# A change to a kernel

A Trainium2 kernel in raw Bass. Each change is traced through the code before it is run; then its result is given, and at the end why.

## The inputs

From the reference program:

~~~python
kernel_name = 'mk_flamingo_gated_d1_seqx_r4_cf50c5'
~~~

The reference program's inputs, by name, type and shape:

~~~text
x: float32 [8, 256, 512]
ctx_2048: float32 [8, 256, 512]
g_xattn: float32 [1]
g_ffn: float32 [1]
L0_xattn_Wq: float32 [512, 512]
L0_xattn_Wk: float32 [128, 512]
L0_xattn_Wv: float32 [128, 512]
L0_xattn_Wfc: float32 [512, 512]
L0_xattn_bfc: float32 [512]
L0_ffn_router_weight: float32 [8, 512]
L0_ffn_sh_gate: float32 [2048, 512]
L0_ffn_sh_up: float32 [2048, 512]
L0_ffn_sh_down: float32 [512, 2048]
L0_ffn_r_gate: float32 [256, 512]
L0_ffn_r_up: float32 [256, 512]
L0_ffn_r_down: float32 [512, 256]
~~~

## The kernel

This version passes the check below. Parts that the changes do not touch are left out, as marked.

~~~python
import numpy as np
import concourse.bass as bass
from concourse import mybir
from contextlib import ExitStack
B, S, D = 8, 256, 512
HEADS, GROUPS, DH = 32, 8, 16
SHARED, ROUTED, EXPERTS = 2048, 256, 8
P = 128
T = B * S
DC = D // P
BLOCK = 2 * S
BLOCKS = T // BLOCK
TILES = BLOCK // P
HC = P // DH
CHUNKS = HEADS // HC
STEPS = 2 * CHUNKS
RH = HEADS // GROUPS
KV = GROUPS * DH
UNITS = 8
# ... lines 20 to 23 left out
VW = 32
SC = 256
SECTIONS = (SHARED + ROUTED) // SC
IC = SC // P
GUW = DC * SC
SECW = 2 * GUW + IC * D
EPS = 1e-5
def build(nc, x, ctxT, wq, wk, wv, wfc, bfc, g_x, g_f, w_ffn, w_r, out):
# ... lines 32 to 35 left out
    with ExitStack() as ctx:
        def sem(name):
            return ctx.enter_context(nc.semaphore(name))
        def sb(name, shape, dt=f32, where=ctx):
            return where.enter_context(nc.sbuf_tensor(name, shape, dt))
# ... lines 41 to 45 left out
        mv = sb("mv", [P, 2, T // P, 2])
        rstd = sb("rstd", [P, 2, T // P])
        nmr = sb("nmr", [P, 2, T // P])
        power = sb("power", [P, T // P])
        stats = sb("stats", [P, T // P, 6])
        xn = sb("xn", [P, 4, D])
        wr_raw = sb("wr_raw", [P, DC * EXPERTS])
        wr = sb("wr", [P, DC, 32])
        att = ExitStack()
        wq_h = sb("wq_h", [P, DC, D], f32r, att)
        wq_l = sb("wq_l", [P, DC, D], f32r, att)
        wkv_h = sb("wkv_h", [P, 2, DC, KV], f32r, att)
        wkv_l = sb("wkv_l", [P, 2, DC, KV], f32r, att)
        xnT_h = sb("xnT_h", [P, DC, BLOCK], f32r, att)
        xnT_l = sb("xnT_l", [P, DC, BLOCK], f32r, att)
# ... lines 61 to 77 stand in the diff
        tbias = sb("tbias", [P, D], f32, att)
# ... lines 79 to 101 stand in the diff
        hid = sb("hid", [P, IC, BLOCK])
        logT = sb("logT", [P, BLOCK])
        top = sb("top", [P, T // P, EXPERTS])
        comb = sb("comb", [P, 4, T // P])
        bank = [ctx.enter_context(nc.psum_tensor(f"bank{i}", [P, 512], f32)) for i in range(8)]
        SMB, STB, OTB, TPB, PJ = bank[0:2], bank[2:4], bank[4], bank[5], bank[6:8]
# ... lines 108 to 111 left out
        q_wr = [sem(f"q_wr{c}") for c in range(CHUNKS)]
        k_wr = sem("k_wr")
        q_rd = [sem(f"q_rd{c}") for c in range(CHUNKS)]
# ... lines 115 to 122 left out
        xn_ok, x_tr, x_hi, x_lo, xb_ok = sem("xn_ok"), sem("x_tr"), sem("x_hi"), sem("x_lo"), sem("xb_ok")
        q_pr, q_hi, q_lo = sem("q_pr"), sem("q_hi"), sem("q_lo")
        k_pr, k_hi, k_lo = sem("k_pr"), sem("k_hi"), sem("k_lo")
        v_cp, vt_tr, vt_cp = sem("v_cp"), sem("vt_tr"), sem("vt_cp")
        f_mm, f_add, ln2_one, ln2_ok = sem("f_mm"), sem("f_add"), sem("ln2_one"), sem("ln2_ok")
        sm_full, max_ok = sem("sm_full"), sem("max_ok")
        mt_tr, mt_cp = sem("mt_tr"), sem("mt_cp")
        st_full, exp_ok, pv_ok = sem("st_full"), sem("exp_ok"), sem("pv_ok")
        ob_ok, rden_ok, norm_ok, at_ok, a_hi, a_lo = (sem("ob_ok"), sem("rden_ok"), sem("norm_ok"), sem("at_ok"),
                                                      sem("a_hi"), sem("a_lo"))
        w_hi2, w_split, rs2_ok, nm2_ok = sem("w_hi2"), sem("w_split"), sem("rs2_ok"), sem("nm2_ok")
        xn2_ok, x2_tr, x2_hi, x2_lo = sem("xn2_ok"), sem("x2_tr"), sem("x2_hi"), sem("x2_lo")
        gu_full, silu_ok, hid_ok, h_hi, h_lo = sem("gu_full"), sem("silu_ok"), sem("hid_ok"), sem("h_hi"), sem("h_lo")
# ... lines 136 to 141 stand in the diff
            with eng.Fori(1, BLOCKS - 1) as t:
                body(t, False, False)
            body(BLOCKS - 1, False, True)
        def sections(eng, body):
            body(0, 0)
            with eng.Fori(0, (SECTIONS - 3) // 2) as i:
                body(2 * i + 1, 1)
                body(2 * i + 2, 0)
            body(SECTIONS - 2, 1)
            body(SECTIONS - 1, 0)
        @block.sync
        def _(sp):
# ... lines 154 to 159 left out
            def write_q_high(tb, oc):
                sp.wait_ge(q_hi, CHUNKS * tb + oc + 1)
                sp.dma_start(q_scr[0, tb, oc, :, :], r(qx_h[:, oc % 2, :])).then_inc(q_wr[oc], 16)
            def write_q_low(tb, oc):
                sp.wait_ge(q_lo, CHUNKS * tb + oc + 1)
                sp.dma_start(q_scr[1, tb, oc, :, :], r(qx_l[:, oc % 2, :])).then_inc(q_wr[oc], 16)
            def read_q(tb, bb, c, n, fresh):
                if not fresh:
                    sp.wait_ge(st_full, UNITS * n)
                sp.wait_ge(q_wr[c], 32 * (tb + 1))
                for row, part in ((0, 0), (DH, 0), (2 * DH, 1)):
                    src = q_scr[part, tb, c, :, bb * S:(bb + 1) * S].rearrange("(h d) q -> d h q", d=DH)
                    sp.dma_start(r(q_st[row:row + DH, c, :, :]), src).then_inc(q_rd[c], 16)
            def write_k(tb):
                sp.wait_ge(k_hi, tb + 1)
                sp.wait_ge(k_lo, tb + 1)
                sp.dma_start(k_scr[0, tb, :, :], r(kx_h[:, :])).then_inc(k_wr, 16)
                sp.dma_start(k_scr[1, tb, :, :], r(kx_l[:, :])).then_inc(k_wr, 16)
            def read_k(tb, bb):
                sp.wait_ge(k_wr, 32 * (tb + 1))
                for row, part in ((0, 0), (DH, 1), (2 * DH, 0)):
                    src = k_scr[part, tb, :, bb * S:(bb + 1) * S].rearrange("(g d) s -> d g s", d=DH)
                    sp.dma_start(r(k_st[row:row + DH, bb, :, :]), src).then_inc(k_rd[bb], 16)
            def put_max(n, slot):
                sp.wait_ge(mt_cp, n + 1)
                for qt in range(2):
                    sp.dma_start(r(q_st[MROW:MROW + 1, slot, :, qt * P:(qt + 1) * P]),
                                 r(mT[qt * HC:(qt + 1) * HC, :])).then_inc(m_rd, 16)
# ... lines 188 to 202 left out
            sp.dma_start(wfc_raw[:, :], wfc).then_inc(in_wfc, 16)
# ... lines 204 to 212 left out
            def body(t, first, last):
                for s in range(STEPS):
                    n = STEPS * t + s
                    if s == 0:
                        if not first:
                            sp.wait_ge(st_full, UNITS * n)
# ... lines 219 to 248 left out
                    elif s == 0:
                        sp.wait_ge(q_lo, CHUNKS * BLOCKS)
                        sp.wait_ge(k_lo, BLOCKS)
                        sp.wait_ge(v_cp, BLOCKS)
                        for sc in range(2):
                            sp.dma_start(w_raw[:, sc, :], w_ffn[sc, :, :]).then_inc(in_w[sc], 16)
            blocks(sp, body)
            def section(sc, par):
                if isinstance(sc, int) and sc + 2 >= SECTIONS:
                    return
                sp.wait_ge(w_split, sc + 1)
                sp.dma_start(w_raw[:, par, :], w_ffn[sc + 2, :, :]).then_inc(in_w[par], 16)
# ... lines 261 to 271 left out
        def _(pool):
# ... lines 273 to 287 left out
            for lot, (a, b) in enumerate(((0, TILES), (TILES, T // P))):
                pool.wait_ge(bn_two, b)
                root(0, a, b)
                pool.wait_ge(var_ok, lot + 1)
                g.tensor_tensor(rstd[:, 0, a:b], rstd[:, 0, a:b], power[:, 0:b - a], ALU.pow).then_inc(rs_ok, 1)
# ... lines 293 to 309 left out
            def split_w(sc, par):
                pool.wait_ge(in_w[par], 8 * (sc - par) + 16)
                if isinstance(sc, int) and sc == 0:
                    pool.wait_ge(q_lo, CHUNKS * BLOCKS)
                    pool.wait_ge(v_cp, BLOCKS)
                if isinstance(sc, int) and sc == 1:
                    pool.wait_ge(f_add, TILES * BLOCKS)
                    pool.wait_ge(a_lo, STEPS * BLOCKS)
                if not isinstance(sc, int) or sc >= 2:
                    pool.wait_ge(y_full, TILES * BLOCKS * (sc - 1))
                pool.sem_inc(passed)
                g.tensor_copy(w_h[par][:, :], w_raw[:, par, :]).then_inc(w_hi2, 1)
                pool.wait_ge(w_hi2, sc + 1)
# ... lines 323 to 326 left out
            for lot, (a, b) in enumerate(((0, 12), (12, 16))):
                pool.wait_ge(ln2_ok, b)
                root(1, a, b)
                pool.wait_ge(var_ok, lot + 3)
                g.tensor_tensor(rstd[:, 1, a:b], rstd[:, 1, a:b], power[:, 0:b - a], ALU.pow).then_inc(rs2_ok, 1)
# ... lines 332 to 337 left out
        def _(act):
            def copy(out, in_):
                return nc.scalar.activation(out, in_, ACT.Copy)
            def normalise(lot, i, slot):
                tile = xa[:, bass.ds(i, 1), :].rearrange("p a d -> p (a d)")
                return nc.scalar.activation(xn[:, slot, :], tile, ACT.Identity,
                                            bias=nmr[:, lot, bass.ds(i, 1)], scale=rstd[:, lot, bass.ds(i, 1)])
            def xn_tile(tb, j):
                if not (isinstance(tb, int) and tb == 0):
                    act.wait_ge(x_tr, TILES * (tb - 1) + j + 1)
                normalise(0, TILES * tb + j, j).then_inc(xn_ok, 1)
            def cx_high(tb, c):
# ... lines 350 to 352 left out
                copy(cx_h[:, c % 2, :], cx_raw[:, c % 2, :]).then_inc(cx_hi, 1)
            def x_high(tb, j):
                act.wait_ge(x_tr, TILES * tb + j + 1)
                if not (isinstance(tb, int) and tb == 0):
                    act.wait_ge(q_pr, CHUNKS * tb)
                copy(xnT_h[:, :, j * P:(j + 1) * P], PJ[j % 2][:, :].rearrange("p (c q) -> p c q", c=DC)).then_inc(x_hi, 1)
            def q_high(tb, oc):
                act.wait_ge(q_pr, CHUNKS * tb + oc + 1)
                if isinstance(tb, int) and tb == 0:
                    if oc >= 2:
                        act.wait_ge(q_wr[oc - 2], 32)
                else:
                    act.wait_ge(q_wr[(oc + 2) % 4], 32 * (tb + 1) if oc >= 2 else 32 * tb)
                copy(qx_h[:, oc % 2, :], PJ[(oc + 1) % 2][:, :]).then_inc(q_hi, 1)
            def k_high(tb):
# ... lines 368 to 370 left out
                copy(kx_h[:, :], PJ[0][:, :]).then_inc(k_hi, 1)
            def v_copy(tb):
# ... lines 373 to 375 left out
                copy(vT[:, :], PJ[1][:, :]).then_inc(v_cp, 1)
            def vt_copy(tb, bb):
                act.wait_ge(vt_tr, 2 * tb + bb + 1)
                if not (isinstance(tb, int) and tb == 0):
                    act.wait_ge(pv_ok, 4 * (STEPS * (tb - 1) + CHUNKS * (bb + 1)))
                copy(vals[:, bb, :, :, 0:DH],
                     PJ[(bb + 1) % 2][:, 0:S].rearrange("p (k g d) -> p k g d", k=S // P, g=GROUPS)).then_inc(vt_cp, 1)
            act.wait_ge(in_wkv, 32)
            copy(wkv_h[:, :, :, :].rearrange("p a c n -> p (a c n)"), wkv_raw).then_inc(w_hi, 1)
# ... lines 385 to 394 left out
            copy(wq_h[:, :, :].rearrange("p c n -> p (c n)"), wq_raw).then_inc(w_hi, 1)
# ... lines 396 to 405 left out
            copy(wfc_h[:, :, :].rearrange("p c n -> p (c n)"), wfc_raw[:, :]).then_inc(w_hi, 1)
            q_high(0, 2)
            q_high(0, 3)
            vt_copy(0, 0)
            act.wait_ge(nm_ok, 2)
            act.wait_ge(wfc_ok, 1)
            act.wait_ge(wq_ok, 1)
# ... lines 413 to 421 stand in the diff
                    n = STEPS * t + s
                    for u in range(UNITS):
                        p = u // 2
                        act.wait_ge(st_full, UNITS * n + u + 1)
                        if u % 2 == 0 and not (first and s == 0):
                            act.wait_ge(pv_ok, 4 * (n - 1) + p + 1)
                        nc.scalar.activation(probs[:, p, 2 * (u % 2):2 * (u % 2) + 2, :],
                                             STB[u % 2][:, :].rearrange("p (r q) -> p r q", r=2),
                                             ACT.Exp, scale=float(DH) ** -0.5).then_inc(exp_ok, 1)
                        if u == 4 and not (first and s == 0):
# ... lines 432 to 437 stand in the diff
                            xn_tile(nx, u)
                        if s == 0 and u in (2, 4):
                            x_high(nx, u // 2 - 1)
                        if s == 1 and u in (1, 3):
# ... lines 442 to 457 left out
                            q_high(nx, 2)
                        if s == 7 and u == 4:
                            q_high(nx, 3)
                        if s == 7 and u == 6:
# ... lines 462 to 477 stand in the diff
                    act.wait_ge(top_ok, T // P)
                    act.wait_ge(comb_ok, 1)
# ... lines 480 to 497 stand in the diff
                            act.wait_ge(y_full, TILES * (k - 1))
                        copy(hT_h[:, b % 2, ic, :], hid[:, ic, :]).then_inc(h_hi, 1)
            sections(act, section)
        @block.vector
        def _(dve):
            v = nc.vector
            def low(out, psum, high):
                return v.tensor_tensor(out, psum, high.bitcast(f32), ALU.subtract)
            def aggregate(lot, i, done):
                v.bn_aggr(mv[:, lot, i, :], stats[:, i, :]).then_inc(done, 1)
            def x_low(tb, j):
                dve.wait_ge(x_hi, TILES * tb + j + 1)
                sl = slice(j * P, (j + 1) * P)
                low(xnT_l[:, :, sl], PJ[j % 2][:, :].rearrange("p (c q) -> p c q", c=DC), xnT_h[:, :, sl]).then_inc(x_lo, 1)
            def q_low(tb, oc):
                dve.wait_ge(q_hi, CHUNKS * tb + oc + 1)
                low(qx_l[:, oc % 2, :], PJ[(oc + 1) % 2][:, :], qx_h[:, oc % 2, :]).then_inc(q_lo, 1)
            def k_low(tb):
                dve.wait_ge(k_hi, tb + 1)
                low(kx_l[:, :], PJ[0][:, :], kx_h[:, :]).then_inc(k_lo, 1)
            def maximum(n, u, par):
                qt, g2, half = u // 2 % 2, u // 4, u % 2
                dve.wait_ge(sm_full, UNITS * n + u + 1)
# ... lines 521 to 523 left out
                v.tensor_reduce(mcol[:, par, at:at + 2], SMB[u % 2][:, :].rearrange("p (r k) -> p r k", r=2),
                                AX.X, ALU.max).then_inc(max_ok, 1)
            def m_copy(n):
# ... lines 527 to 529 left out
                v.tensor_scalar(mT[:, :], TPB[0:16, 0:P], -1.0, None, ALU.mult).then_inc(mt_cp, 1)
            def tile_of(f):
                return xa[:, bass.ds(f, 1), :].rearrange("p a d -> p (a d)")
            def f_sum(t, bb, qt):
                f = TILES * t + 2 * bb + qt
                dve.wait_ge(f_mm, f + 1)
                dve.wait_ge(xb_ok, f + 1)
                v.scalar_tensor_tensor(tile_of(f), PJ[qt][:, :], tgx[:, :], tile_of(f), ALU.mult, ALU.add).then_inc(f_add, 1)
            def f_stats(t, bb, qt):
                f = TILES * t + 2 * bb + qt
                dve.wait_ge(f_add, f + 1)
                dve.wait_ge(bn_two, T // P)
                v.bn_stats(stats[:, bass.ds(f, 1), :].rearrange("p a k -> p (a k)"), tile_of(f)).then_inc(ln2_one, 1)
            def norm_rows(lot, a, b):
                dve.wait_ge(rs_ok, lot + 1)
                v.scalar_tensor_tensor(nmr[:, 0, a:b], mv[:, 0, a:b, 0], -1.0, rstd[:, 0, a:b],
                                       ALU.mult, ALU.mult).then_inc(nm_ok, 1)
# ... lines 547 to 553 left out
            def cx_low(c):
                dve.wait_ge(cx_hi, c + 1)
                low(cx_l[:, c % 2, :], cx_raw[:, c % 2, :], cx_h[:, c % 2, :]).then_inc(cx_split, 1)
            v.memset(k_st[0:ST, :, :, :].bitcast(f32), 1.0).then_inc(consts, 1)
# ... lines 558 to 576 left out
            v.tensor_scalar(tbias[:, :], tbias[:, :], tgx[:, :], None, ALU.mult).then_inc(tb_ok, 1)
# ... lines 578 to 581 left out
            v.tensor_tensor(wfc_l[:, :, :].rearrange("p c n -> p (c n)"), wfc_raw[:, :],
                            wfc_h[:, :, :].rearrange("p c n -> p (c n)").bitcast(f32),
                            ALU.subtract).then_inc(wfc_ok, 1)
            for u in range(UNITS):
# ... lines 586 to 588 left out
            statistics(3)
            for u in range(UNITS):
                maximum(1, u, 1)
            norm_rows(1, TILES, T // P)
# ... lines 593 to 601 stand in the diff
            def inverse(n):
                dve.wait_ge(ob_ok, n + 1)
                v.reciprocal(rden[:, :], oB[:, :, DH]).then_inc(rden_ok, 1)
            def divide(n):
                dve.wait_ge(rden_ok, n + 1)
                v.tensor_tensor(oN[:, :, :].rearrange("p b (g d) -> p g b d", g=2),
                                oB[:, :, 0:DH].rearrange("p (g b) d -> p g b d", g=2),
                                rden[:, :].rearrange("p (g b) -> p g b", g=2).unsqueeze(3).to_broadcast([P, 2, S // VW, DH]),
                                ALU.mult).then_inc(norm_ok, 1)
                dve.wait_ge(norm_ok, n + 1)
                if not (isinstance(n, int) and n == 0):
                    dve.wait_ge(a_lo, n)
                v.transpose(aT[:, :], oN[:, :, :].rearrange("p b w -> p (b w)")).then_inc(at_ok, 1)
            def body(t, first, last):
                nx = t + 1
                for s in range(STEPS):
                    n = STEPS * t + s
                    prev = not (first and s == 0)
                    for u in range(UNITS):
                        if not last or s + 2 < STEPS:
# ... lines 622 to 628 left out
                        if prev:
                            if u == 1:
                                o_turn(n - 1)
                            if u == 2:
                                inverse(n - 1)
# ... lines 634 to 650 stand in the diff
                            x_low(nx, 1)
                        if s == 1 and u == 6:
                            x_low(nx, 2)
                        if s == 2 and u == 0:
# ... lines 655 to 659 left out
                    if last and s == 3:
                        dve.wait_ge(ln2_one, TILES * t)
                        for i in range(TILES * t):
                            aggregate(1, i, ln2_ok)
            blocks(dve, body)
            N = STEPS * BLOCKS
# ... lines 666 to 689 stand in the diff
                    dve.wait_ge(y_full, TILES * k + j + 1)
# ... lines 691 to 701 stand in the diff
                dve.wait_ge(top_ok, T // P)
                v.tensor_tensor(comb[:, 0, :], top[:, :, 1], top[:, :, 0], ALU.subtract).then_inc(comb_ok, 1)
            def weights():
                dve.wait_ge(e_ok, 1)
# ... lines 706 to 709 left out
                v.tensor_tensor(comb[:, 1, :], comb[:, 1, :], comb[:, 3, :], ALU.mult).then_inc(comb_ok, 1)
                dve.wait_ge(comb_ok, 4)
                v.tensor_tensor(comb[:, 2, :], comb[:, 1, :], comb[:, 3, :], ALU.add).then_inc(comb_ok, 1)
                dve.wait_ge(comb_ok, 5)
                v.tensor_scalar(comb[:, 0, :], comb[:, 2, :], tgf[:, :], None, ALU.mult).then_inc(comb_ok, 1)
                dve.wait_ge(comb_ok, 6)
# ... lines 716 to 739 stand in the diff
                if isinstance(sc, int) and sc == SECTIONS - 1:
                    weights()
                section(sc, par)
            sections(dve, section_w)
# ... lines 744 to 749 stand in the diff
                return mm(out, a_h, b_h, start=False, stop=stop)
            def tr(out, in_):
                return nc.tensor.transpose(out, in_, ident[:, :])
            def x_job(tb, j):
                pe.wait_ge(xn_ok, TILES * tb + j + 1)
                for c in range(DC):
                    last = tr(PJ[j % 2][:, c * P:(c + 1) * P], xn[:, j, c * P:(c + 1) * P])
                last.then_inc(x_tr, 1)
            def q_part(tb, oc, c):
                if c == 0:
                    pe.wait_ge(x_lo, TILES * (tb + 1))
                w = slice(oc * P, (oc + 1) * P)
                last = three(PJ[(oc + 1) % 2][:, :], wq_h[:, c, w], wq_l[:, c, w], xnT_h[:, c, :], xnT_l[:, c, :],
# ... lines 763 to 765 left out
            def kv_part(tb, a, c):
                pe.wait_ge(cx_split, DC * tb + c + 1)
                last = three(PJ[a][:, :], wkv_h[:, a, c, :], wkv_l[:, a, c, :], cx_h[:, c % 2, :], cx_l[:, c % 2, :],
# ... lines 769 to 771 left out
                elif c == DC - 1:
                    last.then_inc(k_pr, 1)
            def vt_job(tb, bb):
                pe.wait_ge(v_cp, tb + 1)
# ... lines 776 to 786 stand in the diff
            def sm_unit(n, u, bb, c):
                qt, g2, half = u // 2 % 2, u // 4, u % 2
                if not (isinstance(n, int) and n == 0 and u < 2):
                    pe.wait_ge(max_ok, UNITS * n + u - 1)
                for j in range(2):
                    last = mm(SMB[u % 2][:, j * S:(j + 1) * S], q_st[0:SM, c, g2 * RH + half * 2 + j, qt * P:(qt + 1) * P],
                              k_st[0:SM, bb, 2 * c + g2, :], start=True, stop=True)
                last.then_inc(sm_full, 1)
            def st_unit(n, u, bb, c):
                g2, kt, half = u // 4, u // 2 % 2, u % 2
                if not (isinstance(n, int) and n == 0 and u < 2):
                    pe.wait_ge(exp_ok, UNITS * n + u - 1)
                h = g2 * RH + half * 2
                mm(STB[u % 2][:, :], k_st[0:ST, bb, 2 * c + g2, kt * P:(kt + 1) * P], q_st[0:ST, c, h:h + 2, :],
                   start=True, stop=True).then_inc(st_full, 1)
            def pv_unit(n, p, bb, c):
                g2, kt = p // 2, p % 2
                pe.wait_ge(exp_ok, UNITS * n + 2 * p + 2)
                if p == 0 and not (isinstance(n, int) and n == 0):
                    pe.wait_ge(ob_ok, n)
                for r in range(RH):
                    last = mm(OTB[32 * r:32 * r + VW, g2 * S:(g2 + 1) * S], vals[:, bb, kt, 2 * c + g2, :],
                              probs[:, p, r, :], start=kt == 0, stop=kt == 1)
                last.then_inc(pv_ok, 1)
# ... lines 811 to 816 stand in the diff
                kv_part(0, 0, c)
                kv_part(0, 1, c)
            for j, (done, count) in enumerate(((k_lo, 1), (v_cp, 1), (x_lo, 1), (x_lo, 2))):
                pe.wait_ge(done, count)
                x_job(0, j)
            pe.wait_ge(wq_ok, 1)
            def q_job(oc):
                if oc >= 2:
                    pe.wait_ge(q_lo, oc - 1)
                for c in range(DC):
                    q_part(0, oc, c)
# ... lines 828 to 842 left out
            def body(t, first, last):
                nx = t + 1
                for s in range(STEPS):
                    n = STEPS * t + s
                    bb, c = s // CHUNKS, s % CHUNKS
# ... lines 848 to 851 left out
                    for u in range(UNITS):
# ... lines 853 to 862 left out
                        if u == 3 and c == 0:
                            pe.wait_ge(vt_cp, 2 * t + bb + 1)
                        if u in (3, 5, 7):
                            pv_unit(n, u // 2 - 1, bb, c)
                        if u == 2 and (not last or s + 1 < STEPS):
                            pe.wait_ge(mt_cp, n + 1)
                            mt_job(n + 1, (s + 1) % 2)
                        part = u % 4
                        if s == 0 and not last:
                            if u == 1:
                                pe.wait_ge(q_lo, CHUNKS * t + 4)
                                x_job(nx, 0)
                            if u == 3:
                                pe.wait_ge(vt_cp, 2 * t + 1)
                                x_job(nx, 1)
                        if s == 0 and u >= 4 and not first:
                            if u == 4 and last:
                                pe.wait_ge(q_lo, CHUNKS * t + 4)
# ... lines 881 to 883 left out
                        if s == 1 and u < 4 and not first:
                            if u == 0 and last:
                                pe.wait_ge(vt_cp, 2 * t + 1)
# ... lines 887 to 889 left out
                        if s == 1 and u in (4, 6) and not last:
                            if first:
                                pe.wait_ge(x_lo, TILES * nx + u // 2 - 1)
                            else:
                                pe.wait_ge(f_add, TILES * t + u // 2 - 3)
                            x_job(nx, u // 2)
                        if s == 2 and u == 1:
                            if last:
                                pe.wait_ge(f_add, TILES * t - 1)
# ... lines 899 to 901 left out
                        if s == 2 and u >= 4 and not last:
                            q_part(nx, 0, part)
                        if s == 3 and not last:
                            if u == 0:
                                pe.wait_ge(vt_cp, 2 * t + 2)
# ... lines 907 to 924 stand in the diff
                            q_part(nx, 1, part)
                        if s == 6 and u < 4 and not last:
                            if u == 0:
                                pe.wait_ge(f_add, TILES * t + 2)
                            q_part(nx, 2, part)
                        if s == 7 and u < 4 and not last:
                            if u == 0:
                                pe.wait_ge(q_lo, CHUNKS * nx + 2)
                            q_part(nx, 3, part)
                        if s == 7 and u == 5 and not last:
# ... lines 935 to 961 stand in the diff
                tok = slice(b * BLOCK, (b + 1) * BLOCK)
                for o, bk in ((0, G[ic]), (GUW, U[ic])):
                    for c in range(DC):
                        w = slice(o + c * SC + ic * P, o + c * SC + (ic + 1) * P)
                        last = three(bk[:, :], w_h[par][:, w], w_l[par][:, w], x2T_h[:, c, tok], x2T_l[:, c, tok],
                                     c == 0, c == DC - 1)
                last.then_inc(gu_full, 1)
# ... lines 969 to 976 stand in the diff
                    for ic in range(IC):
                        w = slice(2 * GUW + ic * D, 2 * GUW + (ic + 1) * D)
# ... lines 979 to 1014 stand in the diff
def kernel(**inputs):
    import concourse.bacc as bacc
    from concourse.bass_utils import run_bass_kernel_spmd
    def arr(name):
        return np.asarray(inputs[name])
    def rows(w):
        return np.ascontiguousarray(w.T.reshape(w.shape[1] // P, P, w.shape[0]).transpose(1, 0, 2)).reshape(P, -1)
# ... lines 1022 to 1045 left out
~~~

## The check

Each version is built for the chip and then run in the instruction-level simulator with its race detector on. The run must end, and the outputs must be finite and agree with the reference within bounds. A version can fail by a data race, a semaphore race, a deadlock, NaN or inf, wrong values, a read of memory that it has not written, or a refusal by the build. The simulator fills memory that was never written with NaN and refuses most reads of bytes that still belong to an earlier tile.

## Change 1, to the kernel above

~~~diff
--- before.py
+++ after.py
@@ -61,17 +61,22 @@
         cx_h = sb("cx_h", [P, 2, BLOCK], f32r, att)
         cx_l = sb("cx_l", [P, 2, BLOCK], f32r, att)
         cx_raw = sb("cx_raw", [P, 2, BLOCK], f32, att)
-        wfc_h = sb("wfc_h", [P, DC, D], f32r, att)
-        wfc_l = sb("wfc_l", [P, DC, D], f32r, att)
         qx_h = sb("qx_h", [P, 2, BLOCK], f32r, att)
         qx_l = sb("qx_l", [P, 2, BLOCK], f32r, att)
         kx_h = sb("kx_h", [P, BLOCK], f32r, att)
         kx_l = sb("kx_l", [P, BLOCK], f32r, att)
         vT = sb("vT", [P, BLOCK], f32, att)
-        vals = sb("vals", [P, 2, S // P, GROUPS, VW], f32, att)
         q_st = sb("q_st", [P, CHUNKS, HC, S], f32r, att)
         k_st = sb("k_st", [P, 2, GROUPS, S], f32r, att)
+        wfc_h = sb("wfc_h", [P, DC, D], f32r, att)
+        wfc_l = sb("wfc_l", [P, DC, D], f32r, att)
+        early = ExitStack()
+        wfc_raw = sb("wfc_raw", [P, DC * D], f32, early)
+        early.close()
+        aT_h = sb("aT_h", [P, DC, S], f32r, att)
+        aT_l = sb("aT_l", [P, DC, S], f32r, att)
         probs = sb("probs", [P, 4, RH, S], f32, att)
+        vals = sb("vals", [P, 2, S // P, GROUPS, VW], f32, att)
         oB = sb("oB", [P, 2 * S // VW, VW], f32, att)
         oN = sb("oN", [P, S // VW, 2 * DH], f32, att)
         aT = sb("aT", [P, S], f32, att)
@@ -79,23 +84,22 @@
         mcol = sb("mcol", [P, 2, 16], f32, att)
         mT = sb("mT", [16, P], f32r, att)
         rden = sb("rden", [P, 16], f32, att)
-        early = ExitStack()
-        wfc_raw = sb("wfc_raw", [P, DC * D], f32, early)
-        early.close()
-        aT_h = sb("aT_h", [P, DC, S], f32r, att)
-        aT_l = sb("aT_l", [P, DC, S], f32r, att)
         att.close()
+        def a_split(high, last_batch):
+            if last_batch:
+                part = qx_h if high else qx_l
+                return part[:, :, :].rearrange("p a (b q) -> p (a b) q", q=S)
+            return aT_h if high else aT_l
         pflat = probs[:, :, :, :].rearrange("p a r s -> p (a r s)")
         wq_raw, wkv_raw = pflat[:, 0:DC * D], pflat[:, DC * D:DC * D + 2 * DC * KV]
         w_raw = sb("w_raw", [P, 2, SECW])
-        w_h = [None, None]
-        w_l = [None, None]
-        w_h[0] = sb("w_h0", [P, SECW], f32r)
-        w_l[0] = sb("w_l0", [P, SECW], f32r)
-        w_h[1] = sb("w_h1", [P, SECW], f32r)
-        w_l[1] = sb("w_l1", [P, SECW], f32r)
+        w_h0 = sb("w_h0", [P, SECW], f32r)
+        w_l0 = sb("w_l0", [P, SECW], f32r)
         x2T_h = sb("x2T_h", [P, DC, T], f32r)
         x2T_l = sb("x2T_l", [P, DC, T], f32r)
+        w_h1 = sb("w_h1", [P, SECW], f32r)
+        w_l1 = sb("w_l1", [P, SECW], f32r)
+        w_h, w_l = (w_h0, w_h1), (w_l0, w_l1)
         hT_h = sb("hT_h", [P, 2, IC, BLOCK], f32r)
         hT_l = sb("hT_l", [P, 2, IC, BLOCK], f32r)
         silu = sb("silu", [P, IC, BLOCK])
@@ -136,6 +140,8 @@
         y_full, acc_ok = sem("y_full"), sem("acc_ok")
         wr_ok, lg_mm, lg_cp, lg_tr, top_ok, comb_ok, e_ok, small = (sem("wr_ok"), sem("lg_mm"), sem("lg_cp"), sem("lg_tr"),
                                                                     sem("top_ok"), sem("comb_ok"), sem("e_ok"), sem("small"))
+        def x2_bank(i):
+            return bank[i] if i < TILES else bank[4 + i % 4]
         block = ctx.enter_context(nc.Block())
         def blocks(eng, body):
             body(0, True, False)
@@ -413,9 +419,21 @@
             act.wait_ge(wkv_ok, 1)
             def a_high(n, c, batch):
                 act.wait_ge(at_ok, n + 1)
-                if not (isinstance(batch, int) and batch == 0):
+                last_batch = isinstance(batch, int) and batch == B - 1
+                if last_batch:
+                    for oc in (2, 3):
+                        act.wait_ge(q_wr[oc], 32 * BLOCKS)
+                elif not (isinstance(batch, int) and batch == 0):
                     act.wait_ge(f_mm, 2 * batch)
-                copy(aT_h[:, c, :], aT[:, :]).then_inc(a_hi, 1)
+                copy(a_split(True, last_batch)[:, c, :], aT[:, :]).then_inc(a_hi, 1)
+            def x2_tile(i):
+                if i == 0 or i == 12:
+                    act.wait_ge(nm2_ok, 1 if i == 0 else 2)
+                if i < TILES:
+                    act.wait_ge(x_tr, T // P - TILES + i + 1)
+                else:
+                    act.wait_ge(x2_tr, i - TILES + 1)
+                normalise(1, i, i % 4).then_inc(xn2_ok, 1)
             def body(t, first, last):
                 nx = t + 1
                 for s in range(STEPS):
@@ -432,6 +450,8 @@
                             a_high(n - 1, (s - 1) % CHUNKS, 2 * t + (s - 1) // CHUNKS)
                         if s == 2 and u == 2:
                             vt_copy(t, 1)
+                        if last and s in (6, 7) and u in (3, 6):
+                            x2_tile(2 * (s - 6) + u // 6)
                         if last:
                             continue
                         if s == 0 and u < 2:
@@ -462,16 +482,12 @@
                             vt_copy(nx, 0)
             blocks(act, body)
             a_high(STEPS * BLOCKS - 1, CHUNKS - 1, B - 1)
-            def x2_tile(i):
-                if i == 0 or i == 12:
-                    act.wait_ge(nm2_ok, 1 if i == 0 else 2)
-                if i >= 4:
-                    act.wait_ge(x2_tr, i - 3)
-                normalise(1, i, i % 4).then_inc(xn2_ok, 1)
             def x2_high(i):
                 act.wait_ge(x2_tr, i + 1)
                 copy(x2T_h[:, :, i * P:(i + 1) * P],
-                     bank[4 + i % 4][:, :].rearrange("p (c q) -> p c q", c=DC)).then_inc(x2_hi, 1)
+                     x2_bank(i)[:, :].rearrange("p (c q) -> p c q", c=DC)).then_inc(x2_hi, 1)
+            for i in range(TILES):
+                x2_high(i)
             def section(sc, par):
                 head = isinstance(sc, int) and sc == 0
                 if isinstance(sc, int) and sc == SECTIONS - 1:
@@ -480,18 +496,17 @@
                     nc.scalar.activation(comb[:, 1, :], comb[:, 0, :], ACT.Exp).then_inc(e_ok, 1)
                 for b in range(BLOCKS):
                     k = BLOCKS * sc + b
-                    if head:
-                        x2_tile(TILES * b)
-                        x2_tile(TILES * b + 1)
-                        for j in range(TILES):
-                            x2_high(TILES * b + j)
-                            if j < 2:
-                                x2_tile(TILES * b + j + 2)
+                    ahead = range(TILES * (b + 1), TILES * (b + 2)) if head and b + 1 < BLOCKS else ()
+                    for i in ahead:
+                        x2_tile(i)
                     for ic in range(IC):
                         act.wait_ge(gu_full, IC * k + ic + 1)
                         if not (head and b == 0):
                             act.wait_ge(hid_ok, IC * (k - 1) + ic + 1)
                         nc.scalar.activation(silu[:, ic, :], bank[2 * ic][:, :], ACT.Silu).then_inc(silu_ok, 1)
+                        if ic == 0:
+                            for i in ahead:
+                                x2_high(i)
                     for ic in range(IC):
                         act.wait_ge(hid_ok, IC * k + ic + 1)
                         if not (head and b < 2):
@@ -593,9 +608,13 @@
             v.memset(wr[:, :, :], 0.0).then_inc(wr_ok, 1)
             dve.wait_ge(wr_ok, 1)
             v.tensor_copy(wr[:, :, 0:EXPERTS], wr_raw[:, :].rearrange("p (c e) -> p c e", c=DC)).then_inc(wr_ok, 1)
-            def a_low(n, c):
+            def a_low(n, c, last_batch):
                 dve.wait_ge(a_hi, n + 1)
-                low(aT_l[:, c, :], aT[:, :], aT_h[:, c, :]).then_inc(a_lo, 1)
+                low(a_split(False, last_batch)[:, c, :], aT[:, :], a_split(True, last_batch)[:, c, :]).then_inc(a_lo, 1)
+            def norm2_rows(lot, a, b):
+                dve.wait_ge(rs2_ok, lot + 1)
+                v.scalar_tensor_tensor(nmr[:, 1, a:b], mv[:, 1, a:b, 0], -1.0, rstd[:, 1, a:b],
+                                       ALU.mult, ALU.mult).then_inc(nm2_ok, 1)
             def o_turn(n):
                 dve.wait_ge(pv_ok, 4 * n + 4)
                 v.transpose(oB[:, :, :].rearrange("p b w -> p (b w)"), OTB[:, :]).then_inc(ob_ok, 1)
@@ -634,17 +653,21 @@
                             if u == 3:
                                 divide(n - 1)
                             if u == 5:
-                                a_low(n - 1, (s - 1) % CHUNKS)
+                                a_low(n - 1, (s - 1) % CHUNKS, last and s > CHUNKS)
                         if u == 2 and (not last or s + 1 < STEPS):
                             m_copy(n + 1)
                         if s == 1 and u in (0, 5) and not first:
                             f_sum(t - 1, 1, u // 5)
                         if s in (2, 3) and u == 5 and not first:
                             f_stats(t - 1, 1, s - 2)
-                        if s == 5 and u in (0, 5):
+                        if s == 5 and u in (0, 5) and not last:
                             f_sum(t, 0, u // 5)
+                        if last and s in (6, 7) and u == 0:
+                            f_sum(t, 0, s - 6)
                         if s == 7 and u in (1, 4):
                             f_stats(t, 0, u // 4)
+                        if last and s == 5 and u == 7:
+                            norm2_rows(0, 0, 12)
                         if last:
                             continue
                         if s == 0 and u == 5:
@@ -666,24 +689,22 @@
             o_turn(N - 1)
             inverse(N - 1)
             divide(N - 1)
-            a_low(N - 1, CHUNKS - 1)
-            for i, (a, b) in enumerate(((0, 12), (12, 16))):
-                if i:
-                    f_sum(BLOCKS - 1, 1, 0)
-                    f_sum(BLOCKS - 1, 1, 1)
-                    f_stats(BLOCKS - 1, 1, 0)
-                    f_stats(BLOCKS - 1, 1, 1)
-                    dve.wait_ge(ln2_one, T // P)
-                    for i2 in range(a, b):
-                        aggregate(1, i2, ln2_ok)
-                dve.wait_ge(rs2_ok, i + 1)
-                v.scalar_tensor_tensor(nmr[:, 1, a:b], mv[:, 1, a:b, 0], -1.0, rstd[:, 1, a:b],
-                                       ALU.mult, ALU.mult).then_inc(nm2_ok, 1)
+            a_low(N - 1, CHUNKS - 1, True)
+            f_sum(BLOCKS - 1, 1, 0)
+            f_sum(BLOCKS - 1, 1, 1)
+            f_stats(BLOCKS - 1, 1, 0)
+            f_stats(BLOCKS - 1, 1, 1)
+            dve.wait_ge(ln2_one, T // P)
+            for i in range(12, T // P):
+                aggregate(1, i, ln2_ok)
             def x2_low(i):
                 sl = slice(i * P, (i + 1) * P)
                 dve.wait_ge(x2_hi, i + 1)
-                low(x2T_l[:, :, sl], bank[4 + i % 4][:, :].rearrange("p (c q) -> p c q", c=DC),
+                low(x2T_l[:, :, sl], x2_bank(i)[:, :].rearrange("p (c q) -> p c q", c=DC),
                     x2T_h[:, :, sl]).then_inc(x2_lo, 1)
+            for i in range(TILES):
+                x2_low(i)
+            norm2_rows(1, 12, T // P)
             def accumulate(k, b, routed):
                 for j in range(TILES):
                     i = TILES * b + j
@@ -691,11 +712,12 @@
                     scale = comb[:, 0, i:i + 1] if routed else tgf[:, :]
                     v.scalar_tensor_tensor(xa[:, i, :], bank[4 + j][:, :], scale, xa[:, i, :],
                                            ALU.mult, ALU.add).then_inc(acc_ok, 1)
-            def router():
+            def logits():
                 dve.wait_ge(lg_mm, 1)
-                v.tensor_copy(logT[:, :], bank[0][:, :]).then_inc(lg_cp, 1)
+                v.tensor_copy(logT[:, :], bank[4][:, :]).then_inc(lg_cp, 1)
+            def top_two():
                 dve.wait_ge(lg_tr, 1)
-                lg = bank[1][:, :].rearrange("p (j b e) -> p j b e", j=TILES, b=BLOCKS)
+                lg = bank[5][:, :].rearrange("p (j b e) -> p j b e", j=TILES, b=BLOCKS)
                 for b in range(BLOCKS):
                     for j in range(TILES):
                         v.max(top[:, TILES * b + j, :], lg[:, j, b, 0:EXPERTS]).then_inc(top_ok, 1)
@@ -716,24 +738,27 @@
             def section(sc, par):
                 head = isinstance(sc, int) and sc == 0
                 tail = isinstance(sc, int) and sc == SECTIONS - 1
-                if isinstance(sc, int) and sc == SECTIONS - 2:
-                    router()
+                routing = isinstance(sc, int) and sc == SECTIONS - 2
                 for b in range(BLOCKS):
                     k = BLOCKS * sc + b
-                    if head:
-                        for j in range(TILES):
-                            x2_low(TILES * b + j)
                     for ic in range(IC):
                         dve.wait_ge(silu_ok, IC * k + ic + 1)
                         if not (head and b == 0):
                             dve.wait_ge(h_lo, IC * (k - 1) + ic + 1)
                         v.tensor_tensor(hid[:, ic, :], bank[2 * ic + 1][:, :], silu[:, ic, :], ALU.mult).then_inc(hid_ok, 1)
+                        if ic == 0 and head and b + 1 < BLOCKS:
+                            for i in range(TILES * (b + 1), TILES * (b + 2)):
+                                x2_low(i)
+                        if ic == 0 and routing and b == 1:
+                            top_two()
                     for ic in range(IC):
                         dve.wait_ge(h_hi, IC * k + ic + 1)
                         v.tensor_tensor(hT_l[:, b % 2, ic, :], hid[:, ic, :], hT_h[:, b % 2, ic, :].bitcast(f32),
                                         ALU.subtract).then_inc(h_lo, 1)
                     if not (head and b == 0):
                         accumulate(k - 1, (b - 1) % BLOCKS, tail and b > 0)
+                    if routing and b == 0:
+                        logits()
                 if tail:
                     accumulate(BLOCKS * SECTIONS - 1, BLOCKS - 1, True)
             def section_w(sc, par):
@@ -744,6 +769,7 @@
         @block.tensor
         def _(pe):
             mm = nc.tensor.matmul
+            N = STEPS * BLOCKS
             def three(out, a_h, a_l, b_h, b_l, start, stop):
                 mm(out, a_h, b_l, start=start, stop=False)
                 mm(out, a_l, b_h, start=False, stop=False)
@@ -776,11 +802,11 @@
                 for kt in range(S // P):
                     last = tr(PJ[(bb + 1) % 2][:, kt * P:(kt + 1) * P], vT[:, bb * S + kt * P:bb * S + (kt + 1) * P])
                 last.then_inc(vt_tr, 1)
-            def f_part(t, bb, qt, c):
+            def f_part(t, bb, qt, c, last_batch=False):
                 if qt == 0:
                     pe.wait_ge(a_lo, STEPS * t + CHUNKS * bb + c + 1)
                 w = slice(qt * P, (qt + 1) * P)
-                last = three(PJ[qt][:, :], aT_h[:, c, w], aT_l[:, c, w], wfc_h[:, c, :], wfc_l[:, c, :],
+                last = three(PJ[qt][:, :], a_split(True, last_batch)[:, c, w], a_split(False, last_batch)[:, c, w], wfc_h[:, c, :], wfc_l[:, c, :],
                              c == 0, c == DC - 1)
                 if c == DC - 1:
                     last.then_inc(f_mm, 1)
@@ -811,6 +837,22 @@
             def mt_job(n, par):
                 pe.wait_ge(max_ok, UNITS * n + UNITS)
                 tr(TPB[0:16, 0:P], mcol[:, par, :]).then_inc(mt_tr, 1)
+            def x2_job(i):
+                pe.wait_ge(xn2_ok, i + 1)
+                if i < 2:
+                    pe.wait_ge(max_ok, UNITS * N)
+                elif i < 4:
+                    pe.wait_ge(exp_ok, UNITS * N)
+                elif i < 2 * TILES:
+                    for done, count in ((ob_ok, N), (mt_cp, N), (f_add, T // P))[max(0, min(i - 4, 2)):min(i - 4, 2) + 1]:
+                        pe.wait_ge(done, count)
+                elif i < 3 * TILES:
+                    pe.wait_ge(x2_lo, i - TILES + 1)
+                else:
+                    pe.wait_ge(acc_ok, i - 3 * TILES + 1)
+                for c in range(DC):
+                    last = tr(x2_bank(i)[:, c * P:(c + 1) * P], xn[:, i % 4, c * P:(c + 1) * P])
+                last.then_inc(x2_tr, 1)
             pe.wait_ge(ident_ok, 1)
             pe.wait_ge(wkv_ok, 1)
             for c in range(DC):
@@ -907,18 +949,26 @@
                             if u == 1:
                                 pe.wait_ge(q_lo, CHUNKS * nx + 1)
                             kv_part(nx, u % 2, u // 2)
-                        if s == 4 and u >= 4:
-                            if u == 4 and last:
-                                pe.wait_ge(vt_cp, 2 * t + 2)
-                            if u == 4 and not last:
+                        if s == 4 and u >= 4 and not last:
+                            if u == 4:
                                 pe.wait_ge(k_lo, nx + 1)
                             f_part(t, 0, 0, part)
-                        if s == 5 and u < 4:
-                            if u == 0 and last:
-                                pe.wait_ge(f_add, TILES * t)
-                            if u == 0 and not last:
+                        if s == 5 and u < 4 and not last:
+                            if u == 0:
                                 pe.wait_ge(v_cp, nx + 1)
                             f_part(t, 0, 1, part)
+                        if s in (5, 6) and u % 2 == 0 and last:
+                            if u == 0 and s == 5:
+                                pe.wait_ge(vt_cp, 2 * t + 2)
+                            if u == 0 and s == 6:
+                                pe.wait_ge(f_add, TILES * t)
+                            f_part(t, 0, s - 5, u // 2)
+                        if s == 7 and last and u in (2, 4, 7):
+                            if u == 2:
+                                pe.wait_ge(f_add, TILES * t + 1)
+                            f_part(t, 1, 0, u // 3, True)
+                        if s == 7 and last and u in (3, 6):
+                            x2_job(u // 6)
                         if s == 5 and u >= 4 and not last:
                             if u == 4:
                                 pe.wait_ge(f_add, TILES * t + 1)
@@ -935,27 +985,14 @@
                             pe.wait_ge(q_lo, CHUNKS * nx + 3)
                             vt_job(nx, 0)
             blocks(pe, body)
-            N = STEPS * BLOCKS
             pv_unit(N - 1, 3, 1, CHUNKS - 1)
-            for qt in range(2):
-                pe.wait_ge(f_add, TILES * BLOCKS - 2 - 1 + qt)
-                for c in range(DC):
-                    f_part(BLOCKS - 1, 1, qt, c)
+            x2_job(2)
+            x2_job(3)
+            f_part(BLOCKS - 1, 1, 0, CHUNKS - 1, True)
+            pe.wait_ge(f_add, T // P - 2)
+            for c in range(DC):
+                f_part(BLOCKS - 1, 1, 1, c, True)
             G, U, Y = bank[0:4:2], bank[1:4:2], bank[4:8]
-            def x2_job(i):
-                pe.wait_ge(xn2_ok, i + 1)
-                if i < TILES:
-                    if i == 0:
-                        pe.wait_ge(f_add, TILES * BLOCKS)
-                        pe.wait_ge(ob_ok, N)
-                        pe.wait_ge(a_lo, N)
-                elif i < 2 * TILES:
-                    pe.wait_ge(x2_lo, i - TILES + 1)
-                else:
-                    pe.wait_ge(acc_ok, i - 2 * TILES + 1)
-                for c in range(DC):
-                    last = tr(Y[i % 4][:, c * P:(c + 1) * P], xn[:, i % 4, c * P:(c + 1) * P])
-                last.then_inc(x2_tr, 1)
             def gate_up(k, b, par, ic, free):
                 if free:
                     pe.wait_ge(hid_ok, IC * (k - 1) + ic + 1)
@@ -969,8 +1006,8 @@
             def down(k, b, par, head):
                 pe.wait_ge(h_lo, IC * (k + 1))
                 for j in range(TILES):
-                    if head and b < 3:
-                        pe.wait_ge(x2_lo, TILES * (b + 1) + j + 1)
+                    if head and b < 2:
+                        pe.wait_ge(x2_lo, TILES * (b + 2) + j + 1)
                     else:
                         pe.wait_ge(acc_ok, TILES * (k - 1) + j + 1)
                     tok = slice(j * P, (j + 1) * P)
@@ -979,36 +1016,45 @@
                         last = three(Y[j][:, :], hT_h[:, b % 2, ic, tok], hT_l[:, b % 2, ic, tok],
                                      w_h[par][:, w], w_l[par][:, w], ic == 0, ic == IC - 1)
                     last.then_inc(y_full, 1)
-            def router():
-                pe.wait_ge(hid_ok, IC * BLOCKS * (SECTIONS - 2) - 1)
+            def logits(k):
                 pe.wait_ge(wr_ok, 2)
+                pe.wait_ge(acc_ok, TILES * k + 1)
                 for c in range(DC):
                     for part in (x2T_l, x2T_h):
                         for b in range(BLOCKS):
-                            last = mm(bank[0][32 * b:32 * b + 32, :], wr[:, c, :],
+                            last = mm(bank[4][32 * b:32 * b + 32, :], wr[:, c, :],
                                       part[:, c, b * BLOCK:(b + 1) * BLOCK].bitcast(f32),
                                       start=c == 0 and part is x2T_l, stop=c == DC - 1 and part is x2T_h)
                 last.then_inc(lg_mm, 1)
+            def logits_turn(k):
                 pe.wait_ge(lg_cp, 1)
+                pe.wait_ge(acc_ok, TILES * k + 2)
                 for j in range(TILES):
-                    last = tr(bank[1][:, j * P:(j + 1) * P], logT[:, j * P:(j + 1) * P])
+                    last = tr(bank[5][:, j * P:(j + 1) * P], logT[:, j * P:(j + 1) * P])
                 last.then_inc(lg_tr, 1)
-                pe.wait_ge(top_ok, T // P)
             def section(sc, par):
                 head = isinstance(sc, int) and sc == 0
-                if isinstance(sc, int) and sc == SECTIONS - 2:
-                    router()
+                routing = isinstance(sc, int) and sc == SECTIONS - 2
+                if head:
+                    pe.wait_ge(x2_lo, TILES)
                 pe.wait_ge(w_split, sc + 1)
                 for b in range(BLOCKS):
                     k = BLOCKS * sc + b
-                    if head:
-                        for j in range(TILES):
-                            x2_job(TILES * b + j)
+                    if head and b > 0:
                         pe.wait_ge(x2_lo, TILES * (b + 1))
                     for ic in range(IC):
                         gate_up(k, b, par, ic, not (head and b == 0))
+                        if ic == 0 and head and b + 1 < BLOCKS:
+                            for i in range(TILES * (b + 1), TILES * (b + 2)):
+                                x2_job(i)
+                        if ic == 0 and routing and b == 1:
+                            logits_turn(k - 2)
+                    if routing and b == 1:
+                        pe.wait_ge(top_ok, T // P)
                     if not (head and b == 0):
                         down(k - 1, (b - 1) % BLOCKS, par if b else 1 - par, head)
+                    if routing and b == 0:
+                        logits(k - 1)
             sections(pe, section)
             down(BLOCKS * SECTIONS - 1, BLOCKS - 1, 0, False)
 _OUT = (B, S, D)
~~~

### Trace

1. The diff, hunk by hunk.
   - Allocation: `wfc_h`/`wfc_l`, `wfc_raw`, `aT_h`/`aT_l` and `vals` move inside `att`. After `att.close()`, `w_h1`/`w_l1` come after `x2T_h`/`x2T_l`. `a_split` maps the last batch's attention halves onto `qx_h`/`qx_l`.
   - `x2_bank(i)`: banks 0-3 for tiles 0-3, banks 4-7 afterwards.
   - ScalarE: `a_high` uses `a_split`, and waits on `q_wr[2]`, `q_wr[3]` for batch 7. `x2_tile` 0-3 move into the last block (s 6 and 7). `x2_high` 0-3 run right after the loop, and later tiles run inside section 0.
   - VectorE: `a_low`, `norm2_rows`, moved `f_sum`, `x2_low` 0-3 after the loop, router split into `logits` and `top_two`.
   - TensorE: `f_part` with `last_batch`, moved `f_part` calls, `x2_job` moved and given new waits, router moved to banks 4 and 5.

2. Layout of the `att` region, bytes per partition from its start. `wq_h`, `wq_l` take 0-16384; `wkv_h`, `wkv_l` to 24576; `xnT_h`, `xnT_l` to 40960; `cx_h`, `cx_l`, `cx_raw` to 53248. Then `qx_h` is 53248-57344, `qx_l` 57344-61440, `kx_h`/`kx_l` to 65536, `vT` to 67584, `q_st` to 100352, `k_st` to 116736, `wfc_h`/`wfc_l` to 133120, `aT_h`/`aT_l` to 141312 (over `wfc_raw`), `probs` to 157696, `vals` to 161792.

3. Layout after `att.close()`, from the same start. SECW = 2·1024 + 2·512 = 3072 elements, so `w_raw` takes 0-24576, `w_h0` to 36864, `w_l0` to 49152, `x2T_h` (4·2048·4 = 32768) 49152-81920, `x2T_l` to 114688, `w_h1` to 126976, `w_l1` to 139264, `hT_h` to 147456. `w_h0`/`w_l0` lie over `xnT` and `cx_h`/`cx_l`; `split_w` waits for `q_lo` and `v_cp` there. `w_h1`/`w_l1` lie over the tail of `k_st`, `wfc` and `aT`; section 1 waits `f_add` 16 and `a_lo` 32. Those two overlays are covered. `x2T_h` lies over `cx_raw`, `qx_h`, `qx_l`, `kx`, `vT` and part of `q_st`.

4. First entry of the last batch into `qx`. Does `a_high` overwrite data the DMA still has to read? `q_wr[oc]` reaches 32·4 = 128 only after both the high and low writes of chunk oc in the fourth block. Chunks 2 and 3 are the last users of slots 0 and 1. That closes it.

5. Progress in the last block, t = 3. `aggregate` of tiles 0-11 runs at s 3, so the pool can raise `rs2_ok` to 1. `norm2_rows(0, 0, 12)` runs at s 5, u 7, then `x2_tile(0)` at s 6, u 3 waits `nm2_ok` 1. `x2_job(0)` at s 7, u 3 waits `max_ok` 256; VectorE runs the maxima two steps ahead, so those of n = 31 belong to s 5. `f_part(t,0,0,·)` runs at s 5 (u 0, 2, 4, 6), `f_part(t,0,1,·)` at s 6, and `f_sum` at s 6 and 7, u 0, waits `f_mm` 13 and 14. The last batch's c 0, 1, 2 run at s 7, u 2, 4, 7, with c 2 needing `a_lo` 31, produced by `a_low(30)` at s 7, u 5. No cycle appears.

6. PSUM banks. `x2_job` 0, 1 write `SMB`, after the maxima; 2, 3 write `STB`, after `exp_ok` 256. Tiles 4, 5, 6 wait `ob_ok`, `mt_cp`, `f_add` 16 for banks 4, 5, 6. The gate and up matmuls reuse banks 0-3 behind `x2_lo` 4. These close.

7. Now `x2T_h` over `qx_l`. `x2_high(i)` writes `x2T_h[:, :, i * P:(i + 1) * P]`, at 49152 + 8192·c + 512·i. For c = 1: i = 0 gives 57344-57856, i = 1 gives 57856-58368, i = 2 gives 58368-58880, i = 3 gives 58880-59392. In `a_split(False, True)`, chunk c of the low half sits at 57344 + 1024·c, and query half qt adds 512·qt. So i = 0 lands on chunk 0, qt 0; i = 1 on chunk 0, qt 1; i = 2 on chunk 1, qt 0; i = 3 on chunk 1, qt 1. These are stationary operands of the last batch's `f_part`.

8. Are those reads over when the writes occur? For i = 0, `f_part(t,1,0,0,True)` is at s 7, u 2 and `x2_job(0)` follows at u 3. The Trainium skill states on its TensorE page that matmuls start and complete in program order, so `x2_tr` 1 implies that read is done. For i = 2, chunk 1 of qt 0 is read at u 4, before `x2_job(2)`. Both close.

9. For i = 1, the reader is `f_part(BLOCKS - 1, 1, 1, 0, True)`, in the loop issued after `x2_job(2)`, `x2_job(3)`, `f_part(BLOCKS - 1, 1, 0, CHUNKS - 1, True)` and `pe.wait_ge(f_add, T // P - 2)`. The writer waits only `act.wait_ge(x2_tr, i + 1)`, that is `x2_tr` 2, raised by `x2_job(1)` at s 7, u 6, well before that reader. Does anything else on ScalarE hold it? Before it stand `a_high(31, ...)`, which waits `at_ok` 32, and `x2_high(0)`. `at_ok` 32 comes from `divide(31)` on VectorE, which depends on `pv_ok` 128 and not on the final `f_mm`. No wait on `f_mm` 16 or `f_add` 16 precedes `x2_high(1)`.

10. Is the opposite order forced? TensorE must still wait `a_lo` 32 for chunk 3 of qt 0, and `a_low(31)` follows `a_hi` 32. ScalarE raises `a_hi` 32 and goes straight on to `x2_high(0)` and `x2_high(1)`. So the ScalarE write at 57856-58368 and the TensorE read of the same bytes as the low half of chunk 0 are concurrent and unordered. The same holds for i = 3 with chunk 1, qt 1, at 58880-59392, where `x2_tr` 4 is raised by `x2_job(3)`, still ahead of the qt 1 loop.

11. The removed waits explain it: the old `x2_job(0)` held `f_add` 16 and `a_lo` N before any normalised tile, so every `f_part` read preceded every `x2T` write. In the new `x2_job`, `f_add` T // P applies only from i = 6. The other overlays of tiles 0-3 are `cx_raw`, `vT` and `q_st`, whose readers finished in earlier steps.

12. Router: `logits` writes bank 4 after `acc_ok` of that bank, `top_two` reads bank 5, and TensorE waits `top_ok` 16 before the next `down`. This closes. The forecast is that the race detector reports the unordered access to `qx_l` bytes between `x2_high(1)` on ScalarE and the last `f_part` on TensorE; wrong values would only be its consequence.

Verdict before the run: it fails with a data race (chance of passing: 7 in 100).

### Result

The version failed with a data race.

~~~text
RaceCondition: Single-core race (core 0)
READ(qx_l) without proper synchronization with prior op WRITE(x2T_h) which is Activation instruction #379, but this READ is only synchronized with Activation instructions through #377.
Prior Instruction I-1842 : ACT Activation wait:S[x2_tr]>=2 out=[dt.float32r@x2T_h_set+128:[[8192, 128], [2048, 4], [1, 128]]] in=[dt.float32@bank1_set:[[512, 128], [1, 512]], 0, 1, 0] func=ActivationFunctionType.Copy  update:S[x2_hi]++1
Current Instruction I-6542 :  PE Matmult out=[dt.float32@bank7_set:[[512, 128], [1, 512]]] in=[dt.float32r@wfc_h_set:[[2048, 128], [1, 512]], dt.float32r@qx_l_set+128:[[1024, 128], [1, 128]]] start_tensor_calc=False stop_tensor_calc=False tile_size=(128, 128) tile_position=(0, 0) 
~~~

## Trying a fix

Steps 9 and 10 found this. ACT #379, which waits `x2_tr` 2, is `x2_high(1)`; the unsynchronized read of `qx_l_set+128` is chunk 0, query half 1. A repair must hold tiles 1 and 3 until `f_mm` 16; one wait before the loop covers both.

~~~diff
--- before.py
+++ after.py
@@ -487,4 +487,5 @@
                 copy(x2T_h[:, :, i * P:(i + 1) * P],
                      x2_bank(i)[:, :].rearrange("p (c q) -> p c q", c=DC)).then_inc(x2_hi, 1)
+            act.wait_ge(f_mm, T // P)
             for i in range(TILES):
                 x2_high(i)
~~~

`f_mm` reaches 16 when the last `f_part` ends, so every read of `qx_l` precedes every early `x2T_h` write. No cycle appears: that `f_part` needs `a_lo` 32 and `f_add` 14, and ScalarE has already issued `a_high(31)` and tiles 0 to 3 of `x2_tile`. The early transposes keep their places. The remaining risk is a second fault in section 0 or the moved router, which the stopped run never reached; their bank waits recount well. Chance of passing: 87 in 100.

The patched version passed the check.

The run confirms that waiting for `f_mm` 16 orders the `x2T_h` writes after the last `f_part`; the patched version was not run on a chip. This cures the fault. It gives up the overlap of `x2_high(0)` with those matmuls, though that tile's reader was already done; the wait could stand after it. "must hold tiles 1 and 3 until `f_mm` 16" is too strong: moving `qx_l` away from those bytes would also serve.

## Why change 1 failed

The rule is that a write over a buffer's old bytes must be ordered after the last read of those bytes, not merely after its own input is ready. It comes from the overview page of the Trainium skill: engines run in parallel and only semaphores order them. Before the change, `x2_job(0)` waited `f_add` 16 and `a_lo` N, and the attention halves of the last batch lived in `aT_h` and `aT_l`. After it, `x2_high(1)` waits only for `x2_tr` 2, while the last `f_part` has still to read the same bytes as `qx_l`.

The fault is real on a chip too: the late matmul may read `x2T_h` values in place of the low attention half.

The trace in hindsight. The trace's forecast was right. Steps 7 and 9 decided it, and recounting the layout gives the same bytes.

Step 11 is false in "before any normalised tile": the old `f_add` 16 and `a_lo` N waits stood in `x2_job(0)`, so they held the transposes; the old `x2_tile` waited only `nm2_ok` for its first tile. Its conclusion about `x2T` writes stands. Its list of other overlays holds for `x2T_h` alone: tiles 0-3 of `x2T_l` lie over `q_st` and `k_st`, and their `c` = 2 part lies over chunk 3 of `q_st`, which the last step still reads; the `pv_ok` wait in `o_turn(N - 1)` orders those writes.

Step 10's second pair, tile 3 on chunk 1, was not run on its own; the one wait of the patched version covers it too. The pass settles the progress, bank and router doubts of steps 5, 6 and 12 for the simulator. Step 5's maxima rested partly on left-out lines.

To carry over. When a change moves a late phase's first writes forward, or gives an old buffer a new last reader, compute the byte overlap per tile and check that each overlapping write is ordered after the last read of its bytes.
